# A change to a kernel

A Trainium2 kernel in raw Bass. Each change is traced through the code before it is run; then its result is given, and at the end why.

## The inputs

The reference program's inputs, by name, type and shape:

~~~text
x: float32 [16, 224, 512]
ctx_768: float32 [16, 750, 384]
L0_xattn_Wq: float32 [512, 512]
L0_xattn_bq: float32 [512]
L0_xattn_Wk: float32 [512, 384]
L0_xattn_bk: float32 [512]
L0_xattn_Wv: float32 [512, 384]
L0_xattn_bv: float32 [512]
L0_xattn_Wo: float32 [512, 512]
L0_xattn_bo: float32 [512]
L0_ffn_w1: float32 [8, 512, 256]
L0_ffn_b1: float32 [8, 256]
L0_ffn_w2: float32 [8, 256, 512]
L0_ffn_b2: float32 [8, 512]
L0_ffn_centroids: float32 [8, 512]
L0_ffn_w_route: float32 [8, 512]
~~~

## The kernel

This version passes the check below. Parts that the changes do not touch are left out, as marked.

~~~python
from contextlib import ExitStack
import concourse.bass as bass
from concourse import mybir
F32 = mybir.dt.float32
F32R = mybir.dt.float32r
ALU = mybir.AluOpType
ACT = mybir.ActivationFunctionType
AX = mybir.AxisListType
P = 128
B, NQ, D = 16, 224, 512
NKV, C = 750, 384
H, HD = 16, 32
SCALE = 1.0 / float(HD) ** 0.5
EPS = 1e-5
DC, CC = D // P, C // P
QT, QP = 2, NQ // 2
# ... lines 17 to 21 left out
KHALF = ((0, 376), (376, 374))
# ... lines 23 to 26 left out
RSQRT_STEPS = 12
SCRATCH = {}
def rsqrt(dve, done, before, src, eps, guard, v, y, tmp, first=0, last=RSQRT_STEPS):
    steps = [lambda: dve.tensor_scalar(v, src, eps, None, guard),
             lambda: dve.tensor_scalar(y.bitcast(I32), v.bitcast(I32), 1, None, ALU.logical_shift_right),
             lambda: dve.tensor_scalar(y.bitcast(I32), y.bitcast(I32), -1.0, RSQRT_SEED, ALU.mult, ALU.add)]
    for _ in range(3):
        steps += [lambda: dve.tensor_tensor(out=tmp, in0=y, in1=y, op=ALU.mult),
                  lambda: dve.scalar_tensor_tensor(out=tmp, in0=tmp, scalar=-0.5, in1=v, op0=ALU.mult, op1=ALU.mult),
                  lambda: dve.scalar_tensor_tensor(out=y, in0=tmp, scalar=1.5, in1=y, op0=ALU.add, op1=ALU.mult)]
    assert len(steps) == RSQRT_STEPS
    for n in range(first, last):
        if n:
            dve.wait_ge(done, before + n)
        steps[n]().then_inc(done, 1)
    if last == RSQRT_STEPS:
        dve.wait_ge(done, before + last)
# ... lines 44 to 46 left out
        eng.wait_ge(semaphore, n)
GROUPS = B * NG
SB, MB = 2, 3
# ... lines 50 to 56 stand in the diff
NORM_EPS2 = 1e-24
FT = E * DE // P
TB = 512
NB = B * NQ // TB
TILES = (2 * B * NQ + E * (P - 1)) // P
LC = TILES + 1
DUMP = B * NQ
W_PIECES = 2 * E
ACT_EARLY = E + 3
XG, YO = 6, 4
# ... lines 67 to 69 left out
WIDE = D + 4
# ... lines 71 to 95 left out
def expert_phase(nc, x1_d, w1, b1, w2, b2, centroids, w_route, ident_d, gates_dram, out):
    x, ctxT, wqT, bq, wkT, bk, wvT, bv, woT, bo, ident, x1 = SCRATCH["attention"]
    with ExitStack() as es:
        start = -(-nc.sbuf_base // 32) * 32
        es.enter_context(nc.sbuf_tensor("arena", [P, (nc.sbuf_top - start) // 4 - 8], F32))
        def region(at):
            here = [at]
            def take(name, shape, dt=F32):
                offset, size = here[0], 2 if dt == F16 else 4
                for n in shape[1:]:
                    size *= n
                here[0] += -(-size // 32) * 32
                return nc.alloc_sbuf_tensor_at(name, shape, dt, offset=offset)
            return take, here
        def sem(name):
            return es.enter_context(nc.semaphore(name))
        rows = nc.dram_tensor("rows_d", (2 * DUMP + YO, WIDE), F32, kind="Internal").ap()
        sb, here = region(start)
# ... lines 114 to 134 left out
        oT_h, oT_l = sb("oT_h", [P, OS, NQ], F32R), sb("oT_l", [P, OS, NQ], F32R)
        zone_y = here[0]
        bo_s = sb("bo_s", [P, D])
        x_res = sb("x_res", [P, QT, D])
        y_T = sb("y_T", [P, DC, NQ])
        o_s = sb("o_s", [P, NQ])
        rw = sb("rw", [P, DC, 2 * E])
        mneg = sb("mneg", [XU, P], F32R)
        here[0] = zone_end = max(here[0], zone_c + 4 * E * D + 2 * (2 * TT * P + TT * LC))
        bq_s, bk_s, bv_s = sb("bq_s", [P, NG]), sb("bk_s", [P, NG]), sb("bv_s", [P, NG])
        id_s = sb("id_s", [P, P])
        lgs = sb("lgs", [P, TT, E])
        ones, own, mx = sb("ones", [P, HD]), sb("own", [P, GH]), sb("mx", [P, XU])
        stats, mv = sb("stats", [P, QT, 6]), sb("mv", [P, QT, 2])
        ve, rstd, rtmp = sb("ve", [P, QT]), sb("rstd", [P, QT]), sb("rtmp", [P, QT])
# ... lines 150 to 155 stand in the diff
        in_a, end_a = region(start)
        w1_h, w1_l = in_a("w1_h", [P, E, DC, DE], F32R), in_a("w1_l", [P, E, DC, DE], F32R)
        b1_hl, ones_r = in_a("b1_hl", [P, E, DE], F32R), in_a("ones_r", [P, P], F32R)
# ... lines 159 to 161 left out
        assert end_a[0] <= last_at
        table_t, table_x = in_a("table_t", [P, LC], I32), in_a("table_x", [P, LC], I32)
        which, which_i = in_a("which", [1, LC]), in_a("which_i", [1, LC], I32)
        count, tiles_f = in_a("count", [P, E], I32), in_a("tiles_f", [P, E])
        ends, bases = in_a("ends", [P, E]), in_a("bases", [P, E])
        need = in_a("need", [1, YO, LC], I32)
        low, high = in_a("low", [P, 2, TT], F16), in_a("high", [P, 2, TT], F16)
        above = in_a("above", [P, LC])
        empty, slot_f, later = in_a("empty", [P, LC]), in_a("slot_f", [P, LC]), in_a("later", [P, LC])
        assert end_a[0] <= zone_b
# ... lines 172 to 178 stand in the diff
        b1_th, b1_tl = in_q("b1_th", [2 * E, P], F32R), in_q("b1_tl", [2 * E, P], F32R)
# ... lines 180 to 188 stand in the diff
        totals_at = end_t[0]
        run, prod, slot = in_t("run", [P, E, 2 * TT]), in_t("prod", [P, E, 2 * TT]), in_t("slot", [P, E, 2 * TT])
        after_totals = end_t[0]
        spot, spot_i, low_i = in_t("spot", [P, 2, TT]), in_t("spot_i", [P, 2, TT], I32), in_t("low_i", [P, 2, TT], I32)
        row16, tile16 = in_t("row16", [P, P, CHUNK], F16), in_t("tile16", [P, LC, TT], F16)
        hot_tok1 = in_t("hot_tok1", [P, LC, TT], F16)
        assert end_t[0] <= zone_c
# ... lines 196 to 204 stand in the diff
        xTs = in_c("xTs", [P, 2, 2, DC, P], F32R)
        y_out = in_c("y_out", [P, YO, D])
        assert end_c[0] <= zone_end
        in_h, end_h = region(xTs_at)
        hot_row, hot_tok0 = in_h("hot_row", [P, 2 * CHUNKS, P, CHUNK], F16), in_h("hot_tok0", [P, LC, TT], F16)
        hot_tok = (hot_tok0, hot_tok1)
        assert end_h[0] <= zone_end
        S = es.enter_context(nc.psum_tensor("S", [P, SB, 512], F32))
        X = es.enter_context(nc.psum_tensor("X", [P, 2, 512], F32))
        O = es.enter_context(nc.psum_tensor("O", [P, 512], F32))
# ... lines 215 to 224 left out
        r_in, cent_ss, newton_c, cent_done = sem("r_in"), sem("cent_ss"), sem("newton_c"), sem("cent_done")
        y_stat, y_var, newton2, yn_done = sem("y_stat"), sem("y_var"), sem("newton2"), sem("yn_done")
        lg_copied = sem("lg_copied")
# ... lines 228 to 245 left out
        gate_out, need_done, safe = sem("gate_out"), sem("need_done"), sem("safe")
        ew_in = [sem(f"ew_in{n}") for n in range(W_PIECES)]
        ew_hi, ew_lo = sem("ew_hi"), sem("ew_lo")
        route, gap_exp = sem("route"), sem("gap_exp")
        place, sums_full = sem("place"), sem("sums_full")
        col_done, row_done, hot_used = sem("col_done"), sem("row_done"), sem("hot_used")
        table_step, table_done, which_done = sem("table_step"), sem("table_done"), sem("which_done")
        g_in = [sem(f"g_in{n}") for n in range(XG)]
# ... lines 254 to 257 left out
        added = [sem(f"added{n}") for n in range(YO)]
# ... lines 259 to 265 left out
        rc = y_T[:].rearrange("p c n -> p (c n)")[0:2 * E, 0:D]
# ... lines 267 to 273 left out
        def bank_of(kind, n):
            return M[:, UNITS[kind, n][0], :]
        def wait_full(eng, kind, n):
            bank, count = UNITS[kind, n]
            eng.wait_ge(misc_full[bank], count + 1)
        def wait_free(eng, kind, n):
            bank, count = UNITS[kind, n]
            eng.wait_ge(misc_free[bank], count + 1)
        def freed(kind, n):
            return misc_free[UNITS[kind, n][0]]
        def residual_of(b):
            return x_ln if b == B - 1 else x_res
# ... lines 286 to 292 stand in the diff
            return pe.matmul(out, lhs[1], rhs[0], start=False, stop=last)
        gates_of = rows[0:2 * DUMP, D:WIDE].rearrange("(t p i) d -> i p t d", p=QP, i=2)
        pieces = [(w1[e].rearrange("(c p) n -> p c n", p=P), w1_h[:, e], w1_l[:, e]) for e in range(E)]
        pieces += [(w2[e].rearrange("(c p) n -> p c n", p=P), w2_h[:, e], w2_l[:, e]) for e in range(E)]
        XT, HP, Y = S, X, M[:, 0:2, :]
        def ht(i):
            return M[:, 2, :] if i % 2 else O
        with nc.Block() as block:
            @block.sync
            def _(sp):
                def load_w(n, dst, src):
                    sp.dma_start(dst.rearrange("p (c n) -> p c n", n=D),
# ... lines 305 to 313 left out
                def load_res(b):
# ... lines 315 to 321 left out
                    sp.dma_start(x_res[0:QP, :, :], xv[b]).then_inc(res_in, 16)
                def store_x1(b):
                    for qt in range(QT):
                        wait_free(sp, f"O{qt}", b)
                    sp.dma_start(x1v[b], residual_of(b)[0:QP, :, :]).then_inc(x1_out, 16)
                def store_xn(b):
                    sp.wait_ge(yn_done, QT * (b + 1))
                    for i in range(2):
                        sp.dma_start(xnv[b, i], x_res[0:QP, :, :]).then_inc(xn_out, 16)
# ... lines 331 to 404 left out
                wait_full(sp, "O1", B - 1)
# ... lines 406 to 410 left out
                sp.wait_ge(need_done, 1)
# ... lines 412 to 417 left out
                for n in range(YO):
                    sp.wait_ge(added[n], 16 * (len(range(n, TILES, YO)) + 1))
            @block.gpsimd
            def _(pool):
                def ctx_lo_part(b, c):
# ... lines 423 to 425 left out
                    pool.tensor_tensor(out=ctx_l[:, c, :], in0=ctx_r[:, c, :], in1=ctx_h[:, c, :],
                                       op=ALU.subtract).then_inc(ctx_lo, 1)
                def add_step(g, i):
# ... lines 429 to 434 left out
                    if i == 0:
                        if g >= 2:
                            wait_full(pool, "den", g - 2)
                        pool.tensor_tensor(out=total, in0=tiles[0], in1=tiles[1], op=ALU.add).then_inc(sum_step, 1)
                    else:
                        pool.wait_ge(sum_step, 5 * g + i)
                        pool.tensor_tensor(out=total, in0=total, in1=tiles[half], op=ALU.add).then_inc(sum_step, 1)
# ... lines 442 to 445 left out
                def add_bo(b):
# ... lines 447 to 452 left out
                    for qt in range(QT):
                        x = residual_of(b)[0:QP, qt, :]
                        pool.tensor_tensor(out=x, in0=x, in1=bo_s[0:QP, :], op=ALU.add).then_inc(bo_added, 1)
                def ln_rsqrt(b):
# ... lines 457 to 459 left out
                    pool.wait_ge(ln_var, QT * (b + 1))
                    if b:
                        pool.wait_ge(xn_done, QT * b)
                    pool.tensor_scalar(ve[0:QP, :], mv[0:QP, :, 1], EPS, None, ALU.add).then_inc(newton, 1)
# ... lines 464 to 471 left out
                    pool.tensor_scalar(rtmp[0:QP, :], rtmp[0:QP, :], -0.5, 1.5, ALU.mult, ALU.add).then_inc(newton, 1)
# ... lines 473 to 476 left out
                def y_rsqrt(b):
# ... lines 478 to 480 left out
                    v, y, tmp, off = ve2[0:QP, :], rstd2[0:QP, :], rtmp2[0:QP, :], shift2[0:QP, :]
# ... lines 482 to 498 left out
                    sq, ln = square[0:QP, :], length[0:QP, :]
# ... lines 500 to 535 left out
                def after(g):
# ... lines 537 to 557 left out
                    pool.tensor_tensor(out=token16[:, :], in0=token[:, :], in1=upper_half[:, :], op=ALU.add).then_inc(made, 1)
                def first(g, b):
# ... lines 560 to 590 left out
                def gather(i):
                    if i >= XG:
                        pool.wait_ge(t_full, i - XG + 1)
                        pool.wait_ge(y_done, i - XG + 1)
                    pool.indirect_dma_start(out=xg[:, i % XG, :], out_offset=None, in_=rows,
                                            in_offset=bass.IndirectOffsetOnAxis(ap=table_x[:, i:i + 1], axis=0)
                                            ).then_inc(g_in[i % XG], 16)
                def add_rows(i):
# ... lines 599 to 601 left out
                    pool.indirect_dma_start(out=out[:, :],
                                            out_offset=bass.IndirectOffsetOnAxis(ap=table_t[:, i:i + 1], axis=0),
                                            in_=y_out[:, i % YO, :], in_offset=None, bounds_check=DUMP - 1,
                                            oob_is_err=False, compute_op=ALU.add).then_inc(added[i % YO], 16)
# ... lines 606 to 621 left out
            def _(act):
                def w_split(dst, raw, scale, n):
                    act.wait_ge(w_in[n], 16)
                    act.activation(dst[:, :, :], raw.rearrange("p (c n) -> p c n", n=D), ACT.Copy,
                                   scale=scale).then_inc(w_hi, 1)
                def ctx_hi_part(b, c):
# ... lines 628 to 631 left out
                    act.activation(ctx_h[:, c, :], ctx_r[:, c, :], ACT.Copy).then_inc(ctx_hi, 1)
# ... lines 633 to 636 left out
                def ln_apply(b):
                    if b >= B:
                        return
                    act.wait_ge(newton, LN_STEPS * (b + 1))
                    for qt in range(QT):
                        act.activation(x_ln[0:QP, qt, :], x_ln[0:QP, qt, :], ACT.Identity, bias=shift[0:QP, qt:qt + 1],
                                       scale=rstd[0:QP, qt:qt + 1]).then_inc(xn_done, 1)
                def xT_part(b, i):
# ... lines 645 to 649 left out
                    act.activation(xT_h[:, 2 * i:2 * i + 2, :],
                                   bank_of(f"xT{i}", b)[:, 0:2 * NQ].rearrange("p (c n) -> p c n", c=2),
                                   ACT.Copy).then_inc(xT_hi, 1)
# ... lines 653 to 661 left out
                def q_apart(g):
# ... lines 663 to 667 left out
                    for j in range(GH):
                        act.activation(q_own[:, g % 2, j, :], qh_s[:, g % 2, :], ACT.Copy,
                                       scale=own[:, j:j + 1]).then_inc(own_done, 1)
                def k_hi(g, i):
                    if g >= GROUPS:
                        return
                    off, w = KHALF[i]
# ... lines 675 to 680 left out
                def v_out(b, kt):
# ... lines 682 to 690 left out
                    act.activation(v23[0:KP, b % 2, kt, :], bank[0:KP, 2 * P:4 * P],
                                   ACT.Copy).then_inc(freed(f"V{kt}", b), 1)
                def max_out(g):
# ... lines 694 to 698 left out
                    act.activation(mneg[:, :], bank_of("mT", g)[0:XU, 0:P], ACT.Copy, scale=-1.0).then_inc(freed("mT", g), 1)
# ... lines 700 to 710 left out
                def o_copy(g):
# ... lines 712 to 716 left out
                    act.activation(o_s[:, :], O[:, 0:NQ], ACT.Copy).then_inc(ocopy_done, 1)
                def o_hi(g):
# ... lines 719 to 721 left out
                    if g >= OS:
                        wait_full(act, "O1", (g - OS) // NG)
                    act.activation(oT_h[:, g % OS, :], o_s[:, :], ACT.Identity,
                                   bias=bv_s[:, g % NG:g % NG + 1]).then_inc(oh_done, 1)
                def y_apply(b):
                    if not 0 <= b < B:
                        return
                    act.wait_ge(newton2, shifted(b))
                    if b < B - 1:
                        act.wait_ge(x1_out, 16 * (b + 1))
# ... lines 732 to 740 stand in the diff
                    if b and i == 0:
                        wait_full(act, "lg1", b - 1)
                    wait_full(act, f"yT{i}", b)
                    act.activation(y_T[:, 2 * i:2 * i + 2, :],
                                   bank_of(f"yT{i}", b)[:, 0:2 * NQ].rearrange("p (c n) -> p c n", c=2),
                                   ACT.Copy).then_inc(freed(f"yT{i}", b), 1)
# ... lines 747 to 752 left out
                act.activation(squares, rc[0:E, :], ACT.Square, accum_out=css[:, :]).then_inc(cent_ss, 1)
                ln_apply(0)
                w_split(wq_h, raw_q, SCALE, 1)
                xT_part(0, 0)
# ... lines 757 to 762 stand in the diff
                act.wait_ge(consts, 4)
                def w_part(n):
                    src, hi, lo = pieces[n]
                    act.wait_ge(ew_in[n], 16)
                    act.activation(hi, lo.bitcast(F32), ACT.Copy).then_inc(ew_hi, 1)
                def after(g):
                    if g == GROUPS - 1:
# ... lines 770 to 782 stand in the diff
                            w_part(n)
                def first(g, b):
# ... lines 785 to 790 stand in the diff
                    exps(g, 2)
                    k_hi(g + 2, 1)
                    exps(g, 3)
# ... lines 794 to 851 left out
                def fourth(g, b):
# ... lines 853 to 863 left out
                    exps(g, 4)
                    exps(g, 5)
# ... lines 866 to 874 stand in the diff
                    exps(g, 11)
                    max_out(g + 1)
                for g in range(-2, GROUPS + LAST):
                    (first, second, third, fourth)[g % NG](g, g // NG)
# ... lines 879 to 881 left out
                def x_high(i):
# ... lines 883 to 885 left out
                    act.activation(xTs[:, 0, i % 2, :, :], XT[:, i % 2, :].rearrange("p (c n) -> p c n", n=P),
                                   ACT.Copy).then_inc(xh_done, 1)
# ... lines 888 to 892 left out
                def h_high(i):
# ... lines 894 to 896 left out
                    act.activation(hTs[:, 0, i % 2, :, :], ht(i)[:, 0:DE].rearrange("p (c n) -> p c n", n=P),
                                   ACT.Copy).then_inc(hh_done, 1)
                def y_scale(i):
                    act.wait_ge(y_read, i + 1)
                    act.wait_ge(added[i % YO], 16 * (i // YO + 1))
                    act.wait_ge(g_in[i % XG], 16 * (i // XG + 1))
                    act.activation(y_out[:, i % YO, :], y_raw[:, i % 2, :], ACT.Identity,
                                   scale=xg[:, i % XG, D:D + 1]).then_inc(y_done, 1)
# ... lines 905 to 917 left out
            def _(dve):
                def w_rest(dst, hi, raw, scale, n):
                    dve.wait_ge(w_hi, n + 1)
                    dve.scalar_tensor_tensor(out=dst[:, :, :], in0=raw.rearrange("p (c n) -> p c n", n=D),
                                             scalar=scale, in1=hi[:, :, :], op0=ALU.mult,
                                             op1=ALU.subtract).then_inc(w_lo, 1)
                def ln_stats(b):
# ... lines 925 to 927 left out
                    if b:
                        dve.wait_ge(newton, LN_STEPS * b)
                    for qt in range(QT):
                        dve.bn_stats(stats[0:QP, qt, :], x_ln[0:QP, qt, :]).then_inc(ln_stat, 1)
                    dve.wait_ge(ln_stat, QT * (b + 1))
# ... lines 933 to 935 left out
                def xT_rest(b, i):
# ... lines 937 to 939 left out
                    dve.tensor_tensor(out=xT_l[:, 2 * i:2 * i + 2, :],
                                      in0=bank_of(f"xT{i}", b)[:, 0:2 * NQ].rearrange("p (c n) -> p c n", c=2),
                                      in1=xT_h[:, 2 * i:2 * i + 2, :], op=ALU.subtract).then_inc(freed(f"xT{i}", b), 1)
                def q_lo(g):
# ... lines 944 to 946 left out
                    dve.scalar_tensor_tensor(out=ql_s[:, g % 2, :], in0=bank_of("Q", g)[:, 0:NQ],
                                             scalar=bq_s[:, g % NG:g % NG + 1], in1=qh_s[:, g % 2, :], op0=ALU.add,
                                             op1=ALU.subtract).then_inc(freed("Q", g), 1)
                def k_lo(g, i):
                    if g >= GROUPS:
                        return
                    off, w = KHALF[i]
                    dve.wait_ge(kh_done, 2 * g + i + 1)
                    dve.scalar_tensor_tensor(out=kl_s[:, g % 2, off:off + w], in0=bank_of(f"K{i}", g)[:, 0:w],
                                             scalar=bk_s[:, g % NG:g % NG + 1], in1=kh_s[:, g % 2, off:off + w],
                                             op0=ALU.add, op1=ALU.subtract).then_inc(freed(f"K{i}", g), 1)
                def maximum(g, u):
# ... lines 959 to 963 left out
                    dve.tensor_reduce(mx[:, u:u + 1], X[:, :, 0:HALF[0][1]], AX.XY, ALU.max).then_inc(max_done, 1)
                def invert(g):
# ... lines 966 to 969 left out
                    dve.reciprocal(den, den).then_inc(inverted, 1)
                def normalise(g):
# ... lines 972 to 975 left out
                    dve.tensor_tensor(out=o_s[:, :], in0=o_s[:, :], in1=bank_of("den", g)[:, 0:NQ],
                                      op=ALU.mult).then_inc(freed("den", g), 1)
                def o_lo(g):
# ... lines 979 to 981 left out
                    dve.scalar_tensor_tensor(out=oT_l[:, g % OS, :], in0=o_s[:, :], scalar=bv_s[:, g % NG:g % NG + 1],
                                             in1=oT_h[:, g % OS, :], op0=ALU.add, op1=ALU.subtract).then_inc(ol_done, 1)
                def residual(b, qt):
                    if not 0 <= b < B:
                        return
                    wait_full(dve, f"O{qt}", b)
                    dve.wait_ge(bo_added, QT * b + qt + 1)
                    x = residual_of(b)[0:QP, qt, :]
# ... lines 990 to 1027 stand in the diff
                    both = bank_of(f"lg{qt}", b)[0:QP, 0:2 * E]
                    kept = lgs[0:QP, QT * b + qt, :]
                    dve.tensor_copy(kept, both[:, E:2 * E]).then_inc(lg_copied, 1)
                    dve.wait_ge(lg_copied, QT * b + qt + 1)
                    dve.scalar_tensor_tensor(out=kept, in0=both[:, 0:E], scalar=length[0:QP, qt:qt + 1], in1=kept,
                                             op0=ALU.mult, op1=ALU.add).then_inc(freed(f"lg{qt}", b), 1)
# ... lines 1034 to 1037 left out
                dve.wait_ge(c_in, 16 * C_LOADS)
                dve.tensor_scalar(bq_s[:, :], bq_s[:, :], SCALE, None, ALU.mult).then_inc(consts, 1)
                dve.tensor_reduce(own[:, :], id_s[:, :].rearrange("p (d j) -> p j d", j=GH), AX.X, ALU.add).then_inc(consts, 1)
# ... lines 1041 to 1046 stand in the diff
                w_rest(wv_l, wv_h, raw_v, 1.0, 2)
                w_rest(wo_l, wo_h, raw_o, 1.0, 3)
                def w_part(n):
                    src, hi, lo = pieces[n]
                    dve.wait_ge(ew_hi, n + 1)
# ... lines 1052 to 1069 stand in the diff
                    maximum(g + 1, 1)
                    maximum(g + 1, 2)
                    k_lo(g + 2, 0)
# ... lines 1073 to 1082 left out
                def second(g, b):
# ... lines 1084 to 1092 left out
                    invert(g - 1)
                    normalise(g - 1)
                    maximum(g + 1, 4)
# ... lines 1096 to 1101 stand in the diff
                    maximum(g + 1, 0)
                    q_lo(g + 2)
                    maximum(g + 1, 1)
# ... lines 1105 to 1135 left out
                lg, cd, ranks = lgs[0:QP, :, :], cand[0:QP, :, :], first_of[0:QP, :, :]
# ... lines 1137 to 1141 left out
                wait_free(dve, "lg1", B - 1)
                dve.tensor_reduce(m1, lg, AX.X, ALU.max).then_inc(route, 1)
                dve.wait_ge(route, 1)
                dve.tensor_tensor(out=cd, in0=lg, in1=over_e(m1), op=ALU.is_equal).then_inc(route, 1)
# ... lines 1146 to 1148 left out
                dve.tensor_reduce(bs, cd, AX.X, ALU.max).then_inc(route, 1)
# ... lines 1150 to 1152 left out
                dve.scalar_tensor_tensor(out=lg, in0=p1.bitcast(F32), scalar=MASKED, in1=lg, op0=ALU.mult,
                                         op1=ALU.add).then_inc(route, 1)
                dve.wait_ge(route, 6)
                dve.tensor_reduce(m2, lg, AX.X, ALU.max).then_inc(route, 1)
                dve.wait_ge(route, 7)
                dve.tensor_tensor(out=gp, in0=m2, in1=m1, op=ALU.subtract).then_inc(route, 1)
                dve.tensor_tensor(out=cd, in0=lg, in1=over_e(m2), op=ALU.is_equal).then_inc(route, 1)
# ... lines 1160 to 1162 left out
                dve.tensor_reduce(bs, cd, AX.X, ALU.max).then_inc(route, 1)
# ... lines 1164 to 1168 left out
                dve.tensor_scalar(g1, gp, 1.0, None, ALU.add).then_inc(route, 1)
                dve.wait_ge(route, 13)
                dve.reciprocal(g1, g1).then_inc(route, 1)
# ... lines 1172 to 1181 left out
                dve.tensor_tensor_scan(runs.rearrange("p e k -> p (e k)"), going[0:QP].rearrange("p e k -> p (e k)"), sums,
                                       0.0, ALU.mult, ALU.add).then_inc(place, 1)
                dve.wait_ge(place, 1)
                dve.tensor_scalar(count[0:QP], runs[:, :, 2 * TT - 1], float(P - 1), None, ALU.add).then_inc(place, 1)
                dve.wait_ge(place, 2)
                dve.tensor_scalar(count[0:QP], count[0:QP], 7, None, ALU.logical_shift_right).then_inc(place, 1)
                dve.wait_ge(place, 3)
                dve.tensor_copy(tiles_f[0:QP], count[0:QP]).then_inc(place, 1)
                dve.wait_ge(place, 4)
                dve.tensor_tensor_scan(ends_q, going[0:QP, 0:E, 1], tiles_f[0:QP], 0.0, ALU.mult, ALU.add).then_inc(place, 1)
                dve.wait_ge(place, 5)
                dve.tensor_tensor(out=bases_q, in0=ends_q, in1=tiles_f[0:QP], op=ALU.subtract).then_inc(place, 1)
                dve.wait_ge(place, 6)
                dve.scalar_tensor_tensor(out=prods, in0=bases_q.unsqueeze(2).broadcast_to([QP, E, 2 * TT]),
                                         scalar=float(P), in1=runs, op0=ALU.mult, op1=ALU.add).then_inc(place, 1)
                dve.wait_ge(place, 7)
                dve.tensor_tensor(out=slots, in0=prods, in1=behinds, op=ALU.subtract).then_inc(place, 1)
# ... lines 1199 to 1202 left out
                dve.tensor_reduce(spot[0:QP].rearrange("p i t -> p (i t)"), by_k(slots), AX.X, ALU.add).then_inc(place, 1)
# ... lines 1204 to 1208 left out
                dve.tensor_scalar(spot_i[0:QP], spot_i[0:QP], 7, None, ALU.logical_shift_right).then_inc(place, 1)
# ... lines 1210 to 1213 left out
                def find_columns(i):
                    if i:
                        dve.wait_ge(col_done, 2 * i)
                    dve.tensor_tensor(out=hot_eq[0:QP], in0=tile16[0:QP],
                                      in1=high[0:QP, i, :].unsqueeze(1).broadcast_to([QP, LC, TT]),
                                      op=ALU.is_equal).then_inc(col_done, 1)
                    dve.wait_ge(col_done, 2 * i + 1)
                    dve.tensor_tensor(out=hot_tok[i][0:QP], in0=hot_eq[0:QP],
                                      in1=token16[0:QP, :].unsqueeze(1).broadcast_to([QP, LC, TT]),
                                      op=ALU.mult).then_inc(col_done, 1)
                def find_rows(i, c):
                    tt, n = slice(CHUNK * c, CHUNK * (c + 1)), CHUNKS * i + c
                    dve.tensor_tensor(out=hot_row[0:QP, n], in0=row16[0:QP],
                                      in1=low[0:QP, i, tt].unsqueeze(1).broadcast_to([QP, P, CHUNK]),
                                      op=ALU.is_equal).then_inc(row_done, 1)
                dve.wait_ge(made, 12)
                dve.wait_ge(xn_out, 32 * B)
                for i in range(2):
# ... lines 1232 to 1237 stand in the diff
                dve.wait_ge(place, 16)
# ... lines 1239 to 1256 stand in the diff
                dve.tensor_scalar(later[:, :], seconds, 0.0, None, ALU.not_equal).then_inc(table_step, 1)
                dve.wait_ge(table_step, 1)
                dve.tensor_tensor(out=slot_f[:, :], in0=seconds, in1=slot_f[:, :], op=ALU.add).then_inc(table_step, 1)
                dve.wait_ge(table_step, 3)
                dve.tensor_scalar(empty[:, :], slot_f[:, :], 0.0, float(DUMP - HALF_TOKENS), ALU.is_equal,
# ... lines 1262 to 1264 left out
                dve.scalar_tensor_tensor(out=slot_f[:, :], in0=slot_f[:, :], scalar=float(HALF_TOKENS), in1=empty[:, :],
                                         op0=ALU.add, op1=ALU.add).then_inc(table_step, 1)
                dve.wait_ge(table_step, 6)
                dve.tensor_tensor(out=slot_f[:, :], in0=slot_f[:, :], in1=above[:, :], op=ALU.subtract).then_inc(table_step, 1)
                dve.wait_ge(table_step, 7)
                dve.tensor_copy(table_t[:, :], slot_f[:, :]).then_inc(table_step, 1)
                dve.scalar_tensor_tensor(out=table_x[:, :], in0=slot_f[:, :], scalar=2.0, in1=later[:, :],
# ... lines 1272 to 1278 stand in the diff
                    dve.tensor_tensor(out=xTs[:, 1, i % 2, :, :], in0=XT[:, i % 2, :].rearrange("p (c n) -> p c n", n=P),
                                      in1=xTs[:, 0, i % 2, :, :], op=ALU.subtract).then_inc(xl_done, 1)
                def h_low(i):
                    dve.wait_ge(hh_done, i + 1)
                    dve.tensor_tensor(out=hTs[:, 1, i % 2, :, :],
                                      in0=ht(i)[:, 0:DE].rearrange("p (c n) -> p c n", n=P),
                                      in1=hTs[:, 0, i % 2, :, :], op=ALU.subtract).then_inc(hl_done, 1)
                def expert_of(i):
                    return dve.value_load(which_i[0:1, i:i + 1], min_val=0, max_val=E - 1)
                def y_bias(i, e):
                    dve.wait_ge(y_full, i + 1)
                    if i >= 2:
                        dve.wait_ge(y_done, i - 1)
                    dve.tensor_tensor(out=y_raw[:, i % 2, :], in0=Y[:, i % 2, :], in1=b2_all[:, e, :],
                                      op=ALU.add).then_inc(y_read, 1)
# ... lines 1294 to 1300 stand in the diff
                    if i + 2 < TILES:
                        x_low(i + 2)
                    y_bias(i, e)
# ... lines 1304 to 1307 left out
            def _(pe):
# ... lines 1309 to 1313 left out
                def transpose_x(b, i):
# ... lines 1315 to 1317 left out
                    pe.wait_ge(xn_done, QT * (b + 1))
                    for c in range(2):
                        for qt in range(QT):
                            o = c * NQ + qt * QP
                            last = pe.transpose(out[:, o:o + QP], x_ln[0:QP, qt, P * (2 * i + c):P * (2 * i + c + 1)],
                                                id_s[0:QP, 0:QP])
                    last.then_inc(full, 1)
                def transpose_y(b, i):
# ... lines 1326 to 1337 stand in the diff
                    if not 0 <= b < B:
                        return
                    out, full = claim(f"lg{qt}", b)
# ... lines 1341 to 1343 left out
                    if qt == 0 and b == 0:
                        wait_free(pe, "rw", 0)
                    for c in range(DC):
                        last = pe.matmul(out[0:QP, 0:2 * E], y_T[:, c, QP * qt:QP * (qt + 1)], rw[:, c, :],
                                         start=c == 0, stop=c == DC - 1)
                    last.then_inc(full, 1)
                def project_k(g, i):
                    if g >= GROUPS:
                        return
                    off, w = KHALF[i]
# ... lines 1354 to 1402 left out
                def transpose_max(g):
# ... lines 1404 to 1407 left out
                    pe.transpose(out[0:XU, 0:P], mx[:, :], id_s[:, :]).then_inc(full, 1)
# ... lines 1409 to 1455 left out
                def project_o(b, qt, part):
                    if not 0 <= b < B:
                        return
                    if part == 0:
                        claim(f"O{qt}", b)
# ... lines 1461 to 1463 left out
                    out, full = M[:, UNITS[f"O{qt}", b][0], :], misc_full[UNITS[f"O{qt}", b][0]]
# ... lines 1465 to 1470 left out
                        last.then_inc(full, 1)
                pe.wait_ge(c_in, 16 * C_LOADS)
# ... lines 1473 to 1479 stand in the diff
                last.then_inc(full, 1)
                pe.wait_ge(w_lo, 1)
                pe.wait_ge(consts, 4)
                pe.wait_ge(cleared, 2)
                def after(g):
                    if g == GROUPS - 1:
                        pe.wait_ge(eb_in, 16)
                        pe.transpose(HP[0:2 * E, 0, 0:P], b1_s[:, :], id_s[:, :]).then_inc(b1_full, 1)
                def first(g, b):
# ... lines 1489 to 1629 left out
                for i in range(2):
                    pe.wait_ge(col_done, 2 * (i + 1))
# ... lines 1632 to 1637 left out
                def fold_x(i):
                    turn = i // XG + 1
                    pe.wait_ge(g_in[i % XG], 16 * turn)
# ... lines 1641 to 1731 left out
~~~

## The check

Each version is built for the chip and then run in the instruction-level simulator with its race detector on. The run must end, and the outputs must be finite and agree with the reference within bounds. A version can fail by a data race, a semaphore race, a deadlock, NaN or inf, wrong values, a read of memory that it has not written, or a refusal by the build. The simulator fills memory that was never written with NaN and refuses most reads of bytes that still belong to an earlier tile. The race detector takes semaphore waits and drains, with what follows from them, as order. Queue order serves between TensorE's matmuls and transposes, except in the row-tile case below; on another engine it does not order a compute instruction's write after an earlier compute instruction's read, whatever the distance. It also counts as data races, when nothing orders them, two engines on one PSUM bank and 32-partition quadrant, reads included; two matmuls from different row tiles of one tiling mode into one bank and quadrant; and two Pool instructions in which different Q7 cores both read or both write the same 16 partitions, the cores being counted from each operand's start partition. A wait on an engine's compute instruction covers its earlier compute instructions. Most reads of SBUF or PSUM bytes last written under another tensor's name are refused, padding included.

## Change 1, to the kernel above

~~~diff
--- before.py
+++ after.py
@@ -50,7 +50,7 @@
 OS = 5
 XU = GH * NQ // P
 LAST = 5
-LN_STEPS, Y_STEPS, LATE_STEPS = 8, 16, 2 * RSQRT_STEPS + 3
+LN_STEPS, Y_STEPS, LATE_STEPS = 8, 16, RSQRT_STEPS + 4
 LATE = B - 1
 E, DE = 8, 256
 TT = B * QT
@@ -150,6 +150,8 @@
         stats2, ve2, rstd2 = sb("stats2", [P, QT, 6]), sb("ve2", [P, QT]), sb("rstd2", [P, QT])
         rtmp2, shift2, mv2 = sb("rtmp2", [P, QT]), sb("shift2", [P, QT]), sb("mv2", [P, QT, 2])
         square, length = sb("square", [P, QT]), sb("length", [P, QT])
+        late_v, late_y, late_t = sb("late_v", [P, 2, QT]), sb("late_y", [P, 2, QT]), sb("late_t", [P, 2, QT])
+        rw_sum, rw_sums, pull = sb("rw_sum", [2 * E, 1]), sb("rw_sums", [P, 2 * E]), sb("pull", [P, 2 * E])
         css, cve, cinv, ctmp = sb("css", [E, 1]), sb("cve", [E, 1]), sb("cinv", [E, 1]), sb("ctmp", [E, 1])
         shift, power, settled = sb("shift", [P, QT]), sb("power", [P, QT]), sb("settled", [P, 1])
         assert here[0] <= nc.sbuf_top
@@ -172,7 +174,9 @@
         in_b, end_b = region(zone_b)
         w2_l, w2_h = in_b("w2_l", [P, E, 2, D], F32R), in_b("w2_h", [P, E, 2, D], F32R)
         after_w2 = end_b[0]
-        xg, y_raw = in_b("xg", [P, XG, WIDE]), in_b("y_raw", [P, 2, D])
+        xg = in_b("xg", [P, XG, WIDE])
+        y_raw_at = end_b[0]
+        y_raw = in_b("y_raw", [P, 2, D])
         hid, hTs = in_b("hid", [P, 2, DE]), in_b("hTs", [P, 2, 2, 2, P], F32R)
         assert end_b[0] <= zone_c
         in_q, end_q = region(q_own_at)
@@ -180,9 +184,7 @@
         assert end_q[0] <= q_own_at + GH * NQ * 4
         in_t, end_t = region(after_w2)
         zero, gate4 = in_t("zero", [YO, WIDE]), in_t("gate4", [P, TT, 2, 4])
-        first_of_at = end_t[0]
         first_of, cand = in_t("first_of", [P, TT, E]), in_t("cand", [P, TT, E])
-        most_at = end_t[0]
         most, runner, best, gap = (in_t(name, [P, TT]) for name in ("most", "runner", "best", "gap"))
         picks, behind, all_one = in_t("picks", [P, E, 2, TT], F32R), in_t("behind", [P, P], F32R), in_t("all_one", [P, P], F32R)
         going = in_t("going", [P, E, 2 * TT])
@@ -196,9 +198,9 @@
         in_e, end_e = region(totals_at)
         hot_eq = in_e("hot_eq", [P, LC, TT], F16)
         assert end_e[0] <= after_totals
-        in_p, end_p = region(first_of_at)
+        in_p, end_p = region(y_raw_at)
         past, landed = in_p("past", [1, LC, E - 1]), in_p("landed", [1, LC])
-        assert end_p[0] <= most_at
+        assert totals_at <= y_raw_at and end_p[0] <= after_totals
         in_c, end_c = region(zone_c)
         b2_all = in_c("b2_all", [P, E, D])
         xTs_at = end_c[0]
@@ -286,7 +288,7 @@
         def roots(b):
             return Y_STEPS * min(b, LATE) + LATE_STEPS * max(0, b - LATE)
         def shifted(b):
-            return roots(b) + (LN_STEPS if b < LATE else RSQRT_STEPS + 1)
+            return roots(b) + (LN_STEPS if b < LATE else LATE_STEPS)
         def split3(pe, out, lhs, rhs, first, last):
             pe.matmul(out, lhs[0], rhs[0], start=first, stop=False)
             pe.matmul(out, lhs[0], rhs[1], start=False, stop=False)
@@ -732,9 +734,10 @@
                     else:
                         act.wait_ge(xn_out, 32 * b)
                         wait_full(act, "yT1", b - 1)
+                    scales = rstd2[0:QP, :] if b < B - 1 else late_y[0:QP, 0, :]
                     for qt in range(QT):
                         act.activation(x_res[0:QP, qt, :], residual_of(b)[0:QP, qt, :], ACT.Identity, bias=shift2[0:QP, qt:qt + 1],
-                                       scale=rstd2[0:QP, qt:qt + 1]).then_inc(yn_done, 1)
+                                       scale=scales[:, qt:qt + 1]).then_inc(yn_done, 1)
                 def yT_part(b, i):
                     if not 0 <= b < B:
                         return
@@ -757,6 +760,7 @@
                 xT_part(0, 1)
                 w_split(wv_h, raw_v, 1.0, 2)
                 wait_full(act, "rw", 0)
+                act.activation(rw_sums[0:QP, :], bank_of("rw", 0)[0:QP, 2 * E * DC:2 * E * (DC + 1)], ACT.Copy)
                 act.activation(rw[:, :, :], bank_of("rw", 0)[:, 0:2 * E * DC].rearrange("p (c e) -> p c e", e=2 * E),
                                ACT.Copy).then_inc(freed("rw", 0), 1)
                 w_split(wo_h, raw_o, 1.0, 3)
@@ -770,13 +774,16 @@
                         act.wait_ge(b1_full, 1)
                         act.wait_ge(x_full, XU * GROUPS)
                         act.activation(b1_th[:, :], HP[0:2 * E, 0, 0:P], ACT.Copy).then_inc(b1_hi, 1)
+                        yT_part(B - 2, 0)
+                        yT_part(B - 2, 1)
+                        w_part(1)
                     if g == GROUPS:
                         act.wait_ge(kst_in[1], 48 * (GROUPS // 2))
                         act.wait_ge(qst_in[1], 48 * (GROUPS // 2))
                         act.wait_ge(pv_done, 3 * GROUPS)
                         wait_full(act, "den", GROUPS - 1)
                         act.wait_ge(b1_both, 32)
-                        for n in range(ACT_EARLY):
+                        for n in range(4, ACT_EARLY):
                             w_part(n)
                     if g == GROUPS + NG - 1:
                         for n in range(ACT_EARLY, W_PIECES):
@@ -785,6 +792,9 @@
                     q_hi(g + 2)
                     q_apart(g + 2)
                     o_copy(g - 1)
+                    if g == GROUPS:
+                        w_part(2)
+                        w_part(3)
                     exps(g, 0)
                     k_hi(g + 2, 0)
                     exps(g, 1)
@@ -866,9 +876,15 @@
                     v_out(b + 1, 3)
                     exps(g, 6)
                     exps(g, 7)
-                    y_apply(b - 1)
-                    yT_part(b - 1, 0)
-                    yT_part(b - 1, 1)
+                    if b < B:
+                        y_apply(b - 1)
+                    if g == GROUPS - 1:
+                        w_part(0)
+                    else:
+                        yT_part(b - 1, 0)
+                        yT_part(b - 1, 1)
+                    if b == B:
+                        y_apply(b - 1)
                     exps(g, 8)
                     exps(g, 9)
                     exps(g, 10)
@@ -990,38 +1006,58 @@
                     dve.tensor_tensor(out=x, in0=bank_of(f"O{qt}", b)[0:QP, :], in1=x,
                                       op=ALU.add).then_inc(freed(f"O{qt}", b), 1)
                 def late_root(b):
-                    n, m = roots(b), mv2[0:QP, :, :]
-                    v, y, tmp, off = ve2[0:QP, :], rstd2[0:QP, :], rtmp2[0:QP, :], shift2[0:QP, :]
-                    sq, ln = square[0:QP, :], length[0:QP, :]
+                    n, var = roots(b), mv2[0:QP, :, 1]
+                    v, y, tmp = late_v[0:QP], late_y[0:QP], late_t[0:QP]
                     dve.wait_ge(y_var, QT * (b + 1))
                     dve.wait_ge(yn_done, QT * b)
-                    rsqrt(dve, newton2, n, m[:, :, 1], EPS, ALU.add, v, y, tmp)
-                    n += RSQRT_STEPS
-                    dve.scalar_tensor_tensor(out=off, in0=m[:, :, 0], scalar=-1.0, in1=y, op0=ALU.mult,
-                                             op1=ALU.mult).then_inc(newton2, 1)
-                    wait_free(dve, "lg1", b - 1)
-                    dve.tensor_tensor(out=sq, in0=m[:, :, 1], in1=y, op=ALU.mult).then_inc(newton2, 1)
+                    dve.tensor_scalar(v[:, 0, :], var, EPS, None, ALU.add).then_inc(newton2, 1)
+                    dve.wait_ge(newton2, n + 1)
+                    dve.reciprocal(tmp[:, 0, :], v[:, 0, :]).then_inc(newton2, 1)
                     dve.wait_ge(newton2, n + 2)
-                    dve.scalar_tensor_tensor(out=sq, in0=sq, scalar=float(D), in1=y, op0=ALU.mult,
-                                             op1=ALU.mult).then_inc(newton2, 1)
+                    dve.tensor_tensor(out=tmp[:, 0, :], in0=var, in1=tmp[:, 0, :], op=ALU.mult).then_inc(newton2, 1)
                     dve.wait_ge(newton2, n + 3)
-                    rsqrt(dve, newton2, n + 3, sq, NORM_EPS2, ALU.max, v, ln, tmp)
+                    dve.tensor_scalar(v[:, 1, :], tmp[:, 0, :], float(D), NORM_EPS2, ALU.mult, ALU.max).then_inc(newton2, 1)
+                    rsqrt(dve, newton2, n + 3, None, None, None, v, y, tmp, first=1)
+                    dve.scalar_tensor_tensor(out=shift2[0:QP, :], in0=mv2[0:QP, :, 0], scalar=-1.0, in1=y[:, 0, :],
+                                             op0=ALU.mult, op1=ALU.mult).then_inc(newton2, 1)
+                def y_stats_half(b, qt):
+                    if b:
+                        dve.wait_ge(newton2, roots(b))
+                    wait_free(dve, f"O{qt}", b)
+                    dve.bn_stats(stats2[0:QP, qt, :], residual_of(b)[0:QP, qt, :]).then_inc(y_stat, 1)
                 def y_stats(b):
                     if not 0 <= b < B:
                         return
                     if b:
                         dve.wait_ge(newton2, roots(b))
-                    for qt in range(QT):
-                        wait_free(dve, f"O{qt}", b)
-                        dve.bn_stats(stats2[0:QP, qt, :], residual_of(b)[0:QP, qt, :]).then_inc(y_stat, 1)
+                    for qt in range(b == B - 1, QT):
+                        y_stats_half(b, qt)
                     dve.wait_ge(y_stat, QT * (b + 1))
                     dve.tensor_copy(settled[:, :], ones[:, 0:1])
                     for qt in range(QT):
                         dve.bn_aggr(mv2[0:QP, qt, :], stats2[0:QP, qt, :]).then_inc(y_var, 1)
                     if b >= LATE:
                         late_root(b)
+                def last_logits(qt):
+                    wait_full(dve, f"lg{qt}", B - 1)
+                    dve.wait_ge(newton2, roots(B))
+                    n = QT * (B - 1) + 2 * qt
+                    raw, kept = bank_of(f"lg{qt}", B - 1)[0:QP, 0:2 * E], lgs[0:QP, QT * (B - 1) + qt, :]
+                    dve.scalar_tensor_tensor(out=pull[0:QP, :], in0=rw_sums[0:QP, :], scalar=mv2[0:QP, qt, 0:1], in1=raw,
+                                             op0=ALU.mult, op1=ALU.subtract).then_inc(lg_copied, 1)
+                    dve.wait_ge(lg_copied, n + 1)
+                    dve.tensor_scalar(pull[0:QP, :], pull[0:QP, :], late_y[0:QP, 0, qt:qt + 1], -1.0, ALU.mult,
+                                      ALU.mult).then_inc(lg_copied, 1)
+                    dve.wait_ge(lg_copied, n + 2)
+                    dve.scalar_tensor_tensor(out=kept, in0=pull[0:QP, 0:E], scalar=late_y[0:QP, 1, qt:qt + 1],
+                                             in1=pull[0:QP, E:2 * E], op0=ALU.mult, op1=ALU.add
+                                             ).then_inc(freed(f"lg{qt}", B - 1), 1)
+                    wait_free(dve, f"lg{qt}", B - 1)
                 def keep_logits(b, qt):
                     if not 0 <= b < B:
+                        return
+                    if b == B - 1:
+                        last_logits(qt)
                         return
                     wait_full(dve, f"lg{qt}", b)
                     dve.wait_ge(newton2, roots(b + 1))
@@ -1041,6 +1077,8 @@
                 dve.wait_ge(cent_ss, 1)
                 rsqrt(dve, newton_c, 0, css[:, :], NORM_EPS2, ALU.max, cve[:, :], cinv[:, :], ctmp[:, :])
                 dve.tensor_scalar(rc[0:E, :], rc[0:E, :], cinv[:, 0:1], None, ALU.mult).then_inc(cent_done, 1)
+                dve.wait_ge(cent_done, 1)
+                dve.tensor_reduce(rw_sum[:, :], rc[:, :], AX.X, ALU.add).then_inc(cent_done, 1)
                 w_rest(wq_l, wq_h, raw_q, SCALE, 1)
                 xT_rest(0, 0)
                 xT_rest(0, 1)
@@ -1052,18 +1090,17 @@
                     dve.tensor_tensor(out=lo, in0=lo.bitcast(F32), in1=hi, op=ALU.subtract).then_inc(ew_lo, 1)
                 def after(g):
                     if g == GROUPS - 1:
+                        w_part(0)
                         dve.wait_ge(b1_hi, 1)
                         dve.tensor_tensor(out=b1_tl[:, :], in0=HP[0:2 * E, 0, 0:P], in1=b1_th[:, :],
                                           op=ALU.subtract).then_inc(b1_lo, 1)
                     if g == GROUPS:
-                        for n in range(6):
+                        for n in range(1, 4):
                             w_part(n)
                     if g == GROUPS + 2:
                         dve.wait_ge(made, 8)
                         dve.tensor_scalar(behind[:, :], iota[:, :], float(DUMP + 1), lane[:, 0:1], ALU.add,
                                           ALU.is_le).then_inc(masks, 1)
-                        for n in range(6, 10):
-                            w_part(n)
                 def first(g, b):
                     maximum(g + 1, 0)
                     q_lo(g + 2)
@@ -1096,6 +1133,10 @@
                     o_lo(g - 1)
                     maximum(g + 1, 5)
                     residual(b - 1, 0)
+                    if g == GROUPS + 1:
+                        y_stats_half(B - 1, 0)
+                        w_part(4)
+                        w_part(5)
                     maximum(g + 1, 6)
                     residual(b - 1, 1)
                 def third(g, b):
@@ -1232,6 +1273,7 @@
                     find_columns(i)
                     for c in range(CHUNKS):
                         find_rows(i, c)
+                dve.wait_ge(col_done, 4)
                 dve.tensor_tensor(out=past[:, :, :], in0=iota[0:1, 0:LC].unsqueeze(2).broadcast_to([1, LC, E - 1]),
                                   in1=ends[0:1, 0:E - 1].unsqueeze(1).broadcast_to([1, LC, E - 1]),
                                   op=ALU.is_ge).then_inc(place, 1)
@@ -1239,18 +1281,6 @@
                 dve.tensor_reduce(which[:, :], past[:, :, :], AX.X, ALU.add).then_inc(place, 1)
                 dve.wait_ge(place, 17)
                 dve.tensor_copy(which_i[:, :], which[:, :]).then_inc(which_done, 1)
-                dve.tensor_tensor(out=past[:, :, :], in0=past[:, :, :],
-                                  in1=tiles_f[0:1, 0:E - 1].unsqueeze(1).broadcast_to([1, LC, E - 1]),
-                                  op=ALU.mult).then_inc(place, 1)
-                dve.wait_ge(place, 18)
-                dve.tensor_reduce(landed[:, :], past[:, :, :], AX.X, ALU.add).then_inc(place, 1)
-                dve.wait_ge(place, 19)
-                for n in range(YO):
-                    dve.tensor_scalar(need[:, n, :], landed[:, :], float(YO - 1 - n), None, ALU.add).then_inc(place, 1)
-                dve.wait_ge(place, 19 + YO)
-                dve.tensor_scalar(need[:, :, :], need[:, :, :], 2, None, ALU.logical_shift_right).then_inc(place, 1)
-                dve.wait_ge(place, 20 + YO)
-                dve.tensor_scalar(need[:, :, :], need[:, :, :], 16.0, 16.0, ALU.mult, ALU.add).then_inc(need_done, 1)
                 dve.wait_ge(hot_used, 2 * CHUNKS)
                 firsts, seconds = ht(0)[:, 0:LC], ht(1)[:, 0:LC]
                 dve.tensor_copy(slot_f[:, :], firsts).then_inc(table_step, 1)
@@ -1272,7 +1302,19 @@
                                          op0=ALU.mult, op1=ALU.add).then_inc(table_step, 1)
                 dve.wait_ge(table_step, 9)
                 dve.tensor_copy(settled[:, :], ones[:, 0:1]).then_inc(table_done, 1)
-                for n in range(10, W_PIECES):
+                dve.tensor_tensor(out=past[:, :, :], in0=past[:, :, :],
+                                  in1=tiles_f[0:1, 0:E - 1].unsqueeze(1).broadcast_to([1, LC, E - 1]),
+                                  op=ALU.mult).then_inc(place, 1)
+                dve.wait_ge(place, 18)
+                dve.tensor_reduce(landed[:, :], past[:, :, :], AX.X, ALU.add).then_inc(place, 1)
+                dve.wait_ge(place, 19)
+                for n in range(YO):
+                    dve.tensor_scalar(need[:, n, :], landed[:, :], float(YO - 1 - n), None, ALU.add).then_inc(place, 1)
+                dve.wait_ge(place, 19 + YO)
+                dve.tensor_scalar(need[:, :, :], need[:, :, :], 2, None, ALU.logical_shift_right).then_inc(place, 1)
+                dve.wait_ge(place, 20 + YO)
+                dve.tensor_scalar(need[:, :, :], need[:, :, :], 16.0, 16.0, ALU.mult, ALU.add).then_inc(need_done, 1)
+                for n in range(6, 11):
                     w_part(n)
                 def x_low(i):
                     dve.wait_ge(xh_done, i + 1)
@@ -1294,7 +1336,10 @@
                 dve.wait_ge(which_done, 1)
                 x_low(0)
                 e = expert_of(0)
+                w_part(11)
                 x_low(1)
+                for n in range(12, W_PIECES):
+                    w_part(n)
                 h_low(0)
                 dve.wait_ge(b2_in, 16)
                 for i in range(TILES):
@@ -1326,12 +1371,18 @@
                     if not 0 <= b < B:
                         return
                     out, full = claim(f"yT{i}", b)
-                    pe.wait_ge(yn_done, QT * (b + 1))
+                    source = x_res
+                    if b == B - 1:
+                        source = residual_of(b)
+                        wait_free(pe, "O0", b)
+                        wait_free(pe, "O1", b)
+                    else:
+                        pe.wait_ge(yn_done, QT * (b + 1))
                     for c in range(2):
                         for qt in range(QT):
                             o = c * NQ + qt * QP
                             last = pe.transpose(out[:, o:o + QP],
-                                                x_res[0:QP, qt, P * (2 * i + c):P * (2 * i + c + 1)],
+                                                source[0:QP, qt, P * (2 * i + c):P * (2 * i + c + 1)],
                                                 id_s[0:QP, 0:QP])
                     last.then_inc(full, 1)
                 def logits(b, qt):
@@ -1473,7 +1524,9 @@
                 transpose_x(0, 0)
                 transpose_x(0, 1)
                 out, full = claim("rw", 0)
-                pe.wait_ge(cent_done, 1)
+                pe.wait_ge(cent_done, 2)
+                pe.matmul(out[0:QP, 2 * E * DC:2 * E * (DC + 1)], rw_sum[:, :].broadcast_to([2 * E, QP]), id_s[0:2 * E, 0:2 * E],
+                          start=True, stop=True)
                 for c in range(DC):
                     last = pe.transpose(out[:, 2 * E * c:2 * E * (c + 1)], rc[:, P * c:P * (c + 1)],
                                         id_s[0:2 * E, 0:2 * E])
~~~

### Trace

1. Most of the hunks, in order.
 - `LATE_STEPS` becomes `RSQRT_STEPS + 4` = 16.
 - New SBUF tensors: `late_v/y/t`, `rw_sum`, `rw_sums`, `pull`.
 - `past`/`landed` move from `first_of_at` to `y_raw_at`.
 - `shifted` uses `LATE_STEPS`.
 - `y_apply` takes its last scale from `late_y`.
 - ACT copies 16 more columns of the "rw" bank.
 - ACT pieces 0 to 3 move earlier, and `yT_part(14)` moves to `after(63)`.
 - In ACT `fourth`, `y_apply(15)` follows `yT_part(15)`.
 - `late_root` is rewritten; `y_stats_half` and `last_logits` are new.
 - DVE adds a reduce into `rw_sum`.
 - DVE `w_part` calls are redistributed, and the `need` block moves after `table_done`.
 - PE transposes raw `x_ln` for b = 15 and adds a matmul in the "rw" bank.

2. Does `newton2` still add up? `roots(15)` = 16·15 = 240 and `roots(16)` = 256. `late_root` increments for the add, reciprocal, multiply and max, which gives 244. Then `rsqrt(... n + 3, ..., first=1)` runs steps 1 to 11. Its first wait is `before + n` = 243 + 1 = 244, and its last is 243 + 12 = 255. The shift makes 256. `shifted(15)` = 240 + 16 = 256. The counts agree. Step 0, with its `None` operands, is a lambda that is never called.

3. Are the in-place uses in `late_root` ordered? `tmp[:, 0, :]` is read by the multiply and then by the max. `rsqrt` step 3 overwrites `tmp` after a wait on 246, which follows both. `y` is read by the shift after the wait for 255. `shift2` was last read by ACT for b = 14, and `dve.wait_ge(yn_done, QT * b)` = 30 covers that. `length` is no longer written here, so the removed `wait_free(dve, "lg1", b - 1)` guards nothing.

4. Are the logits algebraically right? The bank holds raw = x·w. `pull` = mean·sum(w) − raw, then it is multiplied by rstd and −1, giving rstd·(raw − mean·sum(w)). That is the logit of the normalised row. `late_y[:, 1]` is rsqrt(max(D·var/(var + eps), 1e-24)), the same squared length as the old `var*y*D*y`. The values agree up to rounding.

5. Where does sum(w) come from? `tensor_reduce(rw_sum, rc)` reads rows 0 to 15 after `cent_done` 1. Rows 8 to 15 come from a load whose wait is in left-out lines. The old PE transposes read the same rows with the `c_in` and `cent_done` waits printed, and the DVE wait on `cent_ss` sits on that same chain.
 The matmul has K = 16, lhsT 16 × 112 with a zero column step, and rhs a 16 × 16 identity, so row m is `rw_sum[n]` for every m. Its output is columns 64 to 80, inside one 512-column bank. The transposes after it use columns 0 to 64. The Trainium skill's page on PSUM says that `first_mm` clears bits, not data, so columns 64 to 80 survive, since nothing accumulates.

6. Is `rw_sums` published, as its activation has no increment? The next ACT instruction increments `freed("rw", 0)`, and a wait on it covers the earlier one. PE does `wait_free(pe, "rw", 0)` before `logits(0, 0)`, and DVE waits on `lg` full at b = 15. Written and read partitions are both 0:112.

7. `lg_copied`: b = 0 to 14 give 30. For qt 0, n = 30 and the waits are 31 and 32. For qt 1, n = 32 and the waits are 33 and 34. `pull` is rewritten for qt 1 only after `wait_free(dve, "lg0", 15)`, whose increment is on the last reader. Routing later waits on `lg1` free. These close.

8. `y_stats_half(15, 0)` runs in `second(65)`, after `residual(15, 0)`. It waits for `newton2` 240, which follows the b = 14 aggregates, so `stats2[0]` may be overwritten. `range(True, 2)` then does only qt = 1, and `y_stat` reaches 32 as waited. No second write of half 0 occurs.

9. PE's `transpose_y(15)` reads `x_ln` after `wait_free` of O0 and O1, both freed by `residual`. On ACT, `fourth` at g = 67 has b = 16: `yT_part(15)` comes first, then `y_apply(15)`. Could that cycle? The transposes no longer need `yn_done` 32, so no. `y_apply` writes `x_res`, not `x_ln`. Its old readers are covered by `xn_out` and `wait_full(act, "yT1", b - 1)`.

10. Does delaying `yT_part(14)` into `after(63)` deadlock? ACT first waits for `b1_full`, which PE raises in its own `after(63)`. A cycle would need PE to claim yT(14)'s bank again, or to issue `logits(14)`, before that point. Those PE lines are left out, so this stays open with no fault shown.

11. The piece order on ACT is 0; 1; 2, 3; 4 to 10; 11 to 15. On DVE it is 0; 1 to 3; 4, 5; 6 to 10; 11; 12 to 15. Each piece appears once and in order, so `ew_hi >= n + 1` names the right piece. DVE's wait for 6 in `second(65)` is met by ACT's `after(64)`. That ACT wait needs `b1_both`, which follows DVE's `after(63)`. No cycle appears.
 ACT now writes `w1_h` pieces 0 to 3, 16 KiB from `start`, before the `kst_in`, `qst_in` and `pv_done` waits. Which attention tensors lie there is in left-out lines. Whether PE waits on all of `ew_lo` before `fold_x(1)` is also left out.

12. `past` in its new place, in offsets from `after_w2`. `xg` takes 6·516·4 = 12384, so `past` spans 12384 to 14176 (64·7·4 = 1792) and `landed` ends at 14432. `totals_at`: 2080 + 1024 + 1024 + 1024 + 512 + 2048 + 512 + 512 + 2048 = 10784. `after_totals` = 10784 + 6144 = 16928. Both parts of the new assert hold.
 `hot_eq` spans 10784 to 14880 and overlaps `past`. Its last reader raises `col_done` to 4, and `dve.wait_ge(col_done, 4)` stands before the write. `past` is written whole on its partition before being read.

13. After `table_done`, gathers fill `xg`, 0 to 12384, which the new `past` does not touch; the old `first_of_at` place would have collided. The moved block keeps `place`: 17, 18, 19, 23, 24. `y_raw` slot 0, bytes 12384 to 14432, is written by `y_bias(0)` on the same engine. Are `past` and `landed` read out by then? The waits for `place` 19 and 23 follow their last readers. `need_done` is still raised before the expert loop, so SP's wait is met.

14. Operands: the new DVE instructions take at most one PSUM tensor, and their pointer scalars are [P, 1] fp32. SBUF growth is 96 + 32 + 64 + 64 = 256 bytes, under the existing assert.

15. Weighing: every printed count, alias and ordering closes. The riskiest new access is `past` over `hot_eq`, and `dve.wait_ge(col_done, 4)` closes it. What remains is the unseen PE order around `yT(14)` and `ew_lo`, and the tensors under `w1_h`; a failure there would be a deadlock or a race. The forecast is a pass.

Verdict before the run: it passes the check (chance of passing: 75 in 100).

### Result

The version passed the check.

## Why change 1 passed

A near version failed with a data race:

~~~text
RaceCondition: Single-core race (core 0)
WRITE(past_171) without proper synchronization with prior op READ(hot_eq_170) which is DVE instruction #1206, but this WRITE is only synchronized with DVE instructions through #1205.
Prior Instruction I-14180 : DVE TensorTensor wait:S[col_done]>=3 out=[dt.float16@hot_tok1_169_set:[[2048, 112], [1, 2048]]] in=[dt.float16@hot_eq_170_set:[[2048, 112], [1, 2048]], dt.float16@token16_125_set:[[32, 112], [0, 64], [1, 32]]] op=AluOpType.mult  update:S[col_done]++1
[cut]
~~~

From that version to this one:

~~~diff
--- before.py
+++ after.py
@@ -1274,4 +1274,5 @@
                     for c in range(CHUNKS):
                         find_rows(i, c)
+                dve.wait_ge(col_done, 4)
                 dve.tensor_tensor(out=past[:, :, :], in0=iota[0:1, 0:LC].unsqueeze(2).broadcast_to([1, LC, E - 1]),
                                   in1=ends[0:1, 0:E - 1].unsqueeze(1).broadcast_to([1, LC, E - 1]),
~~~

The riskiest edit gives `past` and `landed` a new address. `past` starts at `y_raw_at`, 12384 bytes past `after_w2`, and `landed` ends at 14432. `hot_eq` covers 10784 to 14880, so both lie inside it on partition 0.

`find_columns(1)` reads `hot_eq` to make `hot_tok[1]`, and that multiply raises `col_done` from 3 to 4. The `find_rows` calls that follow wait on nothing printed. Only `dve.wait_ge(col_done, 4)` therefore puts the `is_ge` write of `past` after that read.

The near version differs by that one line. Its message names WRITE `past_171` against READ `hot_eq_170`. The prior instruction, I-14180, waits `col_done>=3`, writes `hot_tok1` and raises `col_done`, so it is the multiply of `find_columns(1)`. It is DVE #1206, and the write was ordered only through #1205.

The deciding rule is the check's: on an engine other than TensorE, queue order does not place a compute instruction's write after an earlier compute instruction's read, whatever the distance. The message shows it applied.

On a chip. No chip run of this version is shown, and a pass in the simulator leaves that open.

The trace in hindsight. The forecast was right. Step 12 decided it: it found the overlap, took `hot_eq` as 10784 to 14880 and `past` as 12384 to 14176, and named the wait that closes it. The near run confirms that reason.

Step 10, on the bank order around `yT_part(14)`, and step 11, on tensors under `w1_h` and on PE's use of `ew_lo`, rested on left-out lines. So did the load of `rc` in step 5 and the Pool root behind `newton2` 240 in step 8. The pass settles these for the check: no race or deadlock was reported. What lies in those lines remains unprinted.

To carry over. When a scratch tensor is moved onto bytes of another tensor used on the same VectorE queue, compute both byte ranges and find a semaphore wait or an explicit drain that covers the old tensor's last read before the new tensor's first write. A wait that covers only the instruction before that read is one count short.
